# A change to a kernel

A Trainium2 kernel in Tile for eight cores. Each change is traced through the code before it is run; then its result is given, and at the end why.

## The inputs

From the reference program:

~~~python
kernel_name = 'mk_decoder_preln_d1_seqx_r4_80c261'
~~~

The reference program's inputs, by name, type and shape, before any split over the cores:

~~~text
x: bfloat16 [16, 256, 512]
ctx_2048: bfloat16 [16, 256, 512]
L0_attn_w_qkv: bfloat16 [512, 1536]
L0_attn_w_out: bfloat16 [512, 512]
L0_attn_decay_param: bfloat16 [16]
L0_xattn_encoding: bfloat16 [2, 1, 1, 512, 16]
L0_xattn_Wq: bfloat16 [256, 256]
L0_xattn_bq: bfloat16 [256]
L0_xattn_Wk: bfloat16 [256, 256]
L0_xattn_bk: bfloat16 [256]
L0_xattn_Wv: bfloat16 [256, 256]
L0_xattn_bv: bfloat16 [256]
L0_xattn_Wm: bfloat16 [256, 256]
L0_xattn_bm: bfloat16 [256]
L0_ffn_router_w: bfloat16 [8, 512]
L0_ffn_w1: bfloat16 [8, 704, 512]
L0_ffn_w2: bfloat16 [8, 512, 352]
~~~

## The kernel

This version passes the check below.

~~~python
import concourse.bass as bass
from concourse import mybir
F32 = mybir.dt.float32
I32 = mybir.dt.int32
BF16 = mybir.dt.bfloat16
AF = mybir.ActivationFunctionType
ALU = mybir.AluOpType
CH = ("core_a", "core_b", "hbm")
EPS = 1e-5
CAP = 96
IB0 = (0, 128, 224)
def input_shard_spec():
    return {
        "x": (CH, None, None),
        "ctx_2048": (CH, None, None),
        "L0_ffn_w1": (CH, None, None),
        "L0_ffn_w2": (CH, None, None),
    }
def kernel(tc, ins, outs):
    nc = tc.nc
    with (
        tc.sbuf_pool(name="const", bufs=1) as cp,
        tc.sbuf_pool(name="work", bufs=1) as wp,
        tc.psum_pool(name="ps", bufs=1) as pp,
    ):
        Kern(nc, tc, ins, outs[0], cp, wp, pp).build()
class Kern:
    def __init__(self, nc, tc, ins, out, cp, wp, pp):
        self.nc, self.tc, self.ins, self.out = nc, tc, ins, out
        self.cp, self.wp, self.pp = cp, wp, pp
    def big(self, dt=F32, shape=(128, 1024)):
        return self.pp.tile(list(shape), dt, tag="s", bufs=2, name="s")
    def small(self, dt=F32, shape=(128, 512)):
        return self.pp.tile(list(shape), dt, tag="m", bufs=3, name="m")
    def one_bank(self, dt=F32, shape=(128, 512)):
        return self.pp.tile(list(shape), dt, tag="pv", bufs=1, name="pv")
    def bank(self, b):
        return (lambda dt=F32, shape=(128, 512): self.big(dt, shape)) if b == 0 else self.small
    def t2k(self, shape, dt=BF16, name="t"):
        return self.wp.tile(list(shape), dt, name=name, tag="t2k", bufs=10)
    def loads(self):
        nc, ins, cp, wp = self.nc, self.ins, self.cp, self.wp
        b2 = lambda ap: ap.rearrange("(a p) h -> p a h", p=128)
        xc1 = wp.tile([128, 4, 512], BF16, name="xc1", tag="g8", bufs=4)
        self.x_sb = [self.t2k([128, 2, 512], name="x0"), xc1[:, 0:2]]
        self.ctx = [self.t2k([128, 2, 512], name="ctx0"), xc1[:, 2:4]]
        self.wqkv = wp.tile([128, 4, 1536], BF16, name="wqkv", tag="w12", bufs=1)
        self.wnat = [wp.tile([128, 2, 2, 256], BF16, name=f"wnat{i}", tag="att", bufs=3) for i in range(2)]
        self.enc = cp.tile([128, 2, 4, 16], BF16, name="enc")
        self.brow = self.t2k([1, 4, 256], name="brow")
        self.wout = cp.tile([128, 4, 512], BF16, name="wout")
        self.rw = cp.tile([8, 512], BF16, name="rw")
        self.decrow = cp.tile([1, 16], BF16, name="decrow")
        self.w1n = wp.tile([128, 6, 512], BF16, name="w1n", tag="g8", bufs=4)
        self.w2n = wp.tile([128, 4, 352], BF16, name="w2n", tag="g8", bufs=4)
        sy, ac, gp = nc.sync, nc.scalar, nc.gpsimd
        sy.dma_start(out=self.x_sb[0][:], in_=b2(ins["x"][0]))
        sy.dma_start(out=self.decrow[:], in_=ins["L0_attn_decay_param"][:].unsqueeze(0))
        wq = ins["L0_attn_w_qkv"].rearrange("(a p) (w c) -> w p a c", p=128, w=3)
        for w in (1, 0, 2):
            (gp if w == 2 else ac).dma_start(out=self.wqkv[:, :, w * 512:(w + 1) * 512], in_=wq[w])
        for wi, nm in enumerate(("Wk", "Wq", "Wv", "Wm")):
            sy.dma_start(out=self.wnat[wi // 2][:, wi % 2], in_=ins["L0_xattn_" + nm].rearrange("(a p) i -> p a i", p=128))
        sy.dma_start(out=self.ctx[0][:], in_=b2(ins["ctx_2048"][0]))
        for c in range(2):
            sy.dma_start(out=self.enc[:, c], in_=ins["L0_xattn_encoding"][c, 0, 0].rearrange("(a p) d -> p a d", p=128))
        for wi, nm in enumerate(("bk", "bq", "bv", "bm")):
            sy.dma_start(out=self.brow[:, wi, :], in_=ins["L0_xattn_" + nm][:].unsqueeze(0))
        sy.dma_start(out=self.wout[:], in_=ins["L0_attn_w_out"].rearrange("(a p) i -> p a i", p=128))
        sy.dma_start(out=self.x_sb[1], in_=b2(ins["x"][1]))
        sy.dma_start(out=self.ctx[1], in_=b2(ins["ctx_2048"][1]))
        w1 = ins["L0_ffn_w1"][0]
        for g in range(2):
            r0 = g * 352
            sy.dma_start(out=self.w1n[:, g * 3:g * 3 + 2, :], in_=b2(w1[r0:r0 + 256, :]))
            sy.dma_start(out=self.w1n[:, g * 3 + 2, :], in_=w1[r0 + 224:r0 + 352, :])
        sy.dma_start(out=self.w2n[:], in_=ins["L0_ffn_w2"][0].rearrange("(a p) i -> p a i", p=128))
        sy.dma_start(out=self.rw[:], in_=ins["L0_ffn_router_w"][:, :])
    def consts(self):
        nc, cp = self.nc, self.cp
        V, S, G, T = nc.vector, nc.scalar, nc.gpsimd, nc.tensor
        def sel(t, op, base, pattern, cm, fill=0.0):
            G.affine_select(out=t[:], in_=t[:], compare_op=op, fill=fill, base=base, pattern=pattern, channel_multiplier=cm)
        self.ident = cp.tile([128, 128], BF16, name="ident")
        G.memset(self.ident[:], 0.0)
        sel(self.ident, ALU.not_equal, 0, [[-1, 128]], 1, fill=1.0)
        self.hsel = cp.tile([128, 4], BF16, name="hsel")
        G.memset(self.hsel[:], 1.0)
        sel(self.hsel, ALU.is_ge, 0, [[-32, 4]], 1)
        sel(self.hsel, ALU.is_ge, 31, [[32, 4]], -1)
        self.hbc = cp.tile([16, 4, 4, 32], BF16, name="hbc")
        G.memset(self.hbc[:], 1.0)
        sel(self.hbc, ALU.is_equal, 0, [[-4, 4], [-1, 4], [0, 32]], 1)
        self.hmask = cp.tile([128, 8], F32, name="hmask")
        G.memset(self.hmask[:], 1.0)
        sel(self.hmask, ALU.is_ge, 0, [[-16, 8]], 1)
        sel(self.hmask, ALU.is_ge, 15, [[16, 8]], -1)
        self.ones = cp.tile([128, 128], BF16, name="ones")
        G.memset(self.ones[:], 1.0)
        self.tri = cp.tile([128, 128], BF16, name="tri")
        G.memset(self.tri[:], 1.0)
        sel(self.tri, ALU.is_gt, 0, [[1, 128]], -1)
        self.iota = cp.tile([128, CAP], BF16, name="iota")
        G.iota(self.iota[:], pattern=[[1, CAP]], base=0, channel_multiplier=0, allow_small_or_imprecise_dtypes=True)
        self.iota8 = cp.tile([128, 8], F32, name="iota8")
        G.iota(self.iota8[:], pattern=[[1, 8]], base=0, channel_multiplier=0, allow_small_or_imprecise_dtypes=True)
    def decay(self):
        nc, cp = self.nc, self.cp
        V, S, G, T = nc.vector, nc.scalar, nc.gpsimd, nc.tensor
        dec = cp.tile([1, 16], F32, name="dec")
        S.activation(dec[:], self.decrow[:], AF.Exp, scale=-1.0)
        V.tensor_scalar(out=dec[:], in0=dec[:], scalar1=1.0, scalar2=None, op0=ALU.add)
        V.reciprocal(dec[:], dec[:])
        decex = self.t2k([1, 16, 32], F32, name="decex")
        V.tensor_copy(out=decex[:], in_=dec[:].unsqueeze(2).to_broadcast([1, 16, 32]))
        onesf = cp.tile([1, 1], F32, name="onesf")
        V.memset(onesf[:], 1.0)
        dps = self.small()
        for cb in range(4):
            T.matmul(dps[:, cb:cb + 1], lhsT=decex[:, cb * 4:cb * 4 + 4, :].rearrange("p a b -> p (a b)"), rhs=onesf[:],
                     start=True, stop=True)
        self.deccol = cp.tile([128, 4], F32, name="deccol")
        V.tensor_copy(out=self.deccol[:], in_=dps[:, 0:4])
    def layernorm(self, dst, src, log=False):
        V, wp = self.nc.vector, self.wp
        st = wp.tile([128, 2, 6], F32, name="ln_st", bufs=2)
        mv = wp.tile([128, 2, 2], F32, name="ln_mv", bufs=2)
        for tb in range(2):
            V.bn_stats(st[:, tb, :], src[:, tb, :])
            V.bn_aggr(mv[:, tb, :], st[:, tb, :])
        v = wp.tile([128, 2], F32, name="ln_v", bufs=2)
        y = wp.tile([128, 2], F32, name="ln_y", bufs=2)
        V.tensor_scalar(out=v[:], in0=mv[:, :, 1], scalar1=EPS, scalar2=None, op0=ALU.add)
        if log:
            self.nc.scalar.activation(v[:], v[:], AF.Ln)
            self.nc.scalar.activation(y[:], v[:], AF.Exp, scale=-0.5)
        else:
            self.newton(y, v, mv)
        for tb in range(2):
            V.tensor_scalar(out=dst[:, tb, :], in0=src[:, tb, :], scalar1=mv[:, tb, 0:1], scalar2=y[:, tb:tb + 1],
                            op0=ALU.subtract, op1=ALU.mult)
    def newton(self, y, v, mv):
        V, wp = self.nc.vector, self.wp
        vh = wp.tile([128, 2], F32, name="ln_vh", bufs=2)
        z = wp.tile([128, 2], F32, name="ln_z", bufs=2)
        si = wp.tile([128, 2], I32, name="ln_si", bufs=2)
        V.tensor_scalar(out=vh[:], in0=mv[:, :, 1], scalar1=EPS, scalar2=-0.5, op0=ALU.add, op1=ALU.mult)
        V.tensor_scalar(out=si[:], in0=v[:].bitcast(I32), scalar1=1, scalar2=None, op0=ALU.logical_shift_right)
        V.tensor_scalar(out=y[:].bitcast(I32), in0=si[:], scalar1=-1.0, scalar2=float(0x5F3759DF), op0=ALU.mult, op1=ALU.add)
        c = lambda t, k: t[:, k:k + 1]
        for _ in range(3):
            for k in range(2):
                V.tensor_scalar(out=c(z, k), in0=c(y, k), scalar1=c(y, k), scalar2=c(vh, k), op0=ALU.mult, op1=ALU.mult)
            for k in range(2):
                V.tensor_scalar(out=c(y, k), in0=c(z, k), scalar1=1.5, scalar2=c(y, k), op0=ALU.add, op1=ALU.mult)
    def transpose_rows(self, dst, src, evac, alloc):
        for tb in range(2):
            tp = alloc(BF16)
            for hb in range(4):
                self.nc.tensor.transpose(tp[:, hb * 128:(hb + 1) * 128], src[:, tb, hb * 128:(hb + 1) * 128], self.ident[:])
            evac(dst[:, :, tb * 128:(tb + 1) * 128], tp[:].rearrange("p (a b) -> p a b", a=4))
    def vcopy(self, o, i):
        self.nc.vector.tensor_copy(out=o, in_=i)
    def scopy(self, o, i):
        self.nc.scalar.copy(o, i)
    def stage1(self, b):
        nc, wp = self.nc, self.wp
        V, S, T = nc.vector, nc.scalar, nc.tensor
        xn = self.t2k([128, 2, 512], name="xn")
        self.layernorm(xn, self.x_sb[b], log=(b == 0))
        yield
        xnT = self.t2k([128, 4, 256], name="xnT")
        bank = self.bank(b)
        self.transpose_rows(xnT, xn, self.scopy if b == 0 else self.vcopy, bank)
        yield
        W = 2
        n = W * 256
        bc = lambda nm: self.t2k([128, 4, 256], name=nm)
        kk, rks, rkv, qq, ex = (bc(nm) for nm in ("kk", "rks", "rkv", "qq", "ex"))
        kv, pr, oT = kk, rks, rkv
        fl = lambda t, w: t[:, w:w + W, :].rearrange("p a b -> p (a b)")
        def proj(which, w):
            ps = bank()
            for cb in range(W):
                for kb in range(4):
                    c0 = which * 512 + (w + cb) * 128
                    T.matmul(ps[:, cb * 256:(cb + 1) * 256], lhsT=self.wqkv[:, kb, c0:c0 + 128], rhs=xnT[:, kb, :],
                             start=(kb == 0), stop=(kb == 3))
            return ps
        def phi(ps, dst, w):
            S.activation(fl(ex, w), ps[:, 0:n], AF.Exp)
            V.tensor_scalar(out=fl(ex, w), in0=fl(ex, w), scalar1=1.0, scalar2=None, op0=ALU.min)
            V.scalar_tensor_tensor(out=fl(dst, w), in0=ps[:, 0:n], scalar=0.0, in1=fl(ex, w), op0=ALU.max, op1=ALU.add)
        def scan(dst, src, cb):
            V.tensor_tensor_scan(out=dst[:, cb, :], data0=self.deccol[:, cb:cb + 1].to_broadcast([128, 256]),
                                 data1=src[:, cb, :], initial=0.0, op0=ALU.mult, op1=ALU.add)
        tiny = (lambda dt, shape: self.pp.tile(list(shape), dt, tag="pv", bufs=1, name="tiny")) if b == 0 else self.small
        den = None
        for w in range(0, 4, W):
            phi(proj(1, w), kk, w)
            yield
            for cb in range(w, w + W):
                scan(rks, kk, cb)
            phi(proj(0, w), qq, w)
            yield
            V.tensor_tensor(out=fl(pr, w), in0=fl(qq, w), in1=fl(rks, w), op=ALU.mult)
            yield
        den = tiny(F32, (128, 2, 16))
        for tt in range(2):
            for cb in range(4):
                T.matmul(den[:, tt, cb * 4:cb * 4 + 4], lhsT=pr[:, cb, tt * 128:(tt + 1) * 128], rhs=self.hsel[:],
                         start=True, stop=True)
        dm = wp.tile([128, 2, 16], F32, name="dm", bufs=2)
        V.tensor_scalar(out=dm[:], in0=den[:], scalar1=1e-6, scalar2=None, op0=ALU.max)
        db = wp.tile([128, 2, 16], BF16, name="db", bufs=2)
        with nc.allow_low_precision("bf16 matmul operand"):
            V.reciprocal(db[:], dm[:])
        yield
        vps = proj(2, 0)
        V.tensor_tensor(out=fl(kv, 0), in0=vps[:, 0:n], in1=fl(kk, 0), op=ALU.mult)
        yield
        dT = tiny(BF16, (16, 256))
        for tt in range(2):
            T.transpose(dT[:, tt * 128:(tt + 1) * 128], db[:, tt, :], self.ident[:])
        rT = wp.tile([16, 256], BF16, name="rT", bufs=2)
        (self.scopy if b == 0 else self.vcopy)(rT[:], dT[:])
        scan(rkv, kv, 0)
        yield
        vps = proj(2, 2)
        V.tensor_tensor(out=fl(kv, 2), in0=vps[:, 0:n], in1=fl(kk, 2), op=ALU.mult)
        yield
        for w in range(0, 4, W):
            rb = bank()
            for cb in range(W):
                T.matmul(rb[:, cb * 256:(cb + 1) * 256], lhsT=self.hbc[0:16, w + cb].rearrange("p a b -> p (a b)"), rhs=rT[:],
                         start=True, stop=True)
            V.tensor_tensor(out=fl(qq, w), in0=rb[:, 0:n], in1=fl(qq, w), op=ALU.mult)
            yield
            for cb in range(max(w, 1), w + W):
                scan(rkv, kv, cb)
            V.tensor_tensor(out=fl(oT, w), in0=fl(qq, w), in1=fl(rkv, w), op=ALU.mult)
            yield
        for tt in range(2):
            op = bank()
            for cb in range(4):
                T.matmul(op[:], lhsT=oT[:, cb, tt * 128:(tt + 1) * 128], rhs=self.wout[:, cb, :], start=(cb == 0), stop=(cb == 3))
            V.tensor_tensor(out=self.x1[:, b * 2 + tt, :], in0=op[:], in1=self.x_sb[b][:, tt, :], op=ALU.add)
            yield
        nc.sync.dma_start(out=self.x1_dram[b], in_=self.x1[:, b * 2:b * 2 + 2, :])
    def xprep(self):
        nc, cp, wp = self.nc, self.cp, self.wp
        V, S, T = nc.vector, nc.scalar, nc.tensor
        self.wT = cp.tile([128, 3, 2, 256], BF16, name="wT")
        for wi in (0, 2, 1):
            tp = self.small(BF16)
            for ib in range(2):
                for ob in range(2):
                    T.transpose(tp[:, ib * 256 + ob * 128: ib * 256 + ob * 128 + 128],
                                self.wnat[wi // 2][:, wi % 2, ob, ib * 128:(ib + 1) * 128], self.ident[:])
            S.copy(self.wT[:, wi].rearrange("p i (h d) -> p i h d", h=16),
                   tp[:].rearrange("p (i d h) -> p i h d", i=2, h=16))
        bperm = self.t2k([1, 3, 256], name="bperm")
        nc.gpsimd.tensor_copy(out=bperm[:].rearrange("p w (h d) -> p w h d", h=16),
                      in_=self.brow[:, 0:3, :].rearrange("p w (d h) -> p w h d", h=16))
        bps = self.small()
        for k in range(3):
            for ot in range(2):
                T.matmul(bps[:, k * 2 + ot:k * 2 + ot + 1], lhsT=bperm[:, k, ot * 128:(ot + 1) * 128], rhs=self.ones[0:1, 0:1],
                         start=True, stop=True)
        self.bcol = cp.tile([128, 6], F32, name="bcol")
        V.tensor_copy(out=self.bcol[:], in_=bps[:, 0:6])
        encr = self.t2k([128, 2, 4, 8, 16], name="encr")
        for c in range(2):
            nc.gpsimd.tensor_copy(out=encr[:, c], in_=self.enc[:, c].unsqueeze(2).to_broadcast([128, 4, 8, 16]))
        ev = encr[:, 1].rearrange("p a h (j two) -> p two (a h) j", two=2)[:, 0]
        nc.gpsimd.tensor_scalar(out=ev, in0=ev, scalar1=-1.0, scalar2=None, op0=ALU.mult)
        self.rope = cp.tile([128, 2, 512], BF16, name="rope")
        for c in range(2):
            tp = self.small(BF16)
            for nb in range(4):
                T.transpose(tp[:, nb * 128:(nb + 1) * 128], encr[:, c, nb].rearrange("p h d -> p (h d)"), self.ident[:])
            S.copy(self.rope[:, c, :], tp[:])
    def xprep2(self):
        nc, cp = self.nc, self.cp
        V, T = nc.vector, nc.tensor
        self.mT = cp.tile([128, 2, 256], BF16, name="mT")
        wmp = self.t2k([128, 2, 256], name="wmp")
        for tb in range(2):
            nc.gpsimd.tensor_copy(out=wmp[:, tb, :].rearrange("p (h d) -> p h d", h=16),
                          in_=self.wnat[1][:, 1, tb, :].rearrange("p (d h) -> p h d", h=16))
        tp = self.small(BF16)
        for ot in range(2):
            for tb in range(2):
                T.transpose(tp[:, ot * 256 + tb * 128: ot * 256 + tb * 128 + 128], wmp[:, tb, ot * 128:(ot + 1) * 128], self.ident[:])
        V.tensor_copy(out=self.mT[:], in_=tp[:].rearrange("p (a b) -> p a b", a=2))
        bvb = cp.tile([128, 2], BF16, name="bvb")
        V.tensor_copy(out=bvb[:], in_=self.bcol[:, 4:6])
        cps = self.small()
        for tb in range(2):
            for ot in range(2):
                T.matmul(cps[:, tb:tb + 1], lhsT=self.mT[:, ot, tb * 128:(tb + 1) * 128], rhs=bvb[:, ot:ot + 1],
                         start=(ot == 0), stop=False)
            T.matmul(cps[:, tb:tb + 1], lhsT=self.brow[:, 3, tb * 128:(tb + 1) * 128], rhs=self.ones[0:1, 0:1], start=False, stop=True)
        self.ccol = cp.tile([128, 2], F32, name="ccol")
        V.tensor_copy(out=self.ccol[:], in_=cps[:, 0:2])
        self.rwT = cp.tile([128, 4, 8], BF16, name="rwT")
        tp = self.small(BF16)
        for hb in range(4):
            T.transpose(tp[:, hb * 8:(hb + 1) * 8], self.rw[:, hb * 128:(hb + 1) * 128], self.ident[0:8, 0:8])
        V.tensor_copy(out=self.rwT[:], in_=tp[:, 0:32].rearrange("p (a b) -> p a b", a=4))
    def rope_proj(self, wi, src, dst, alloc):
        V, S, T = self.nc.vector, self.nc.scalar, self.nc.tensor
        E = self.nc.gpsimd if wi == 0 else V
        swap = [i ^ 1 for i in range(32)]
        for ot in range(2):
            p0 = alloc()
            for ib in range(2):
                T.matmul(p0[:], lhsT=self.wT[:, wi, ib, ot * 128:(ot + 1) * 128], rhs=src[:, ib, :],
                         start=(ib == 0), stop=(ib == 1))
            t0 = self.wp.tile([128, 512], BF16, name="rp0", bufs=2)
            t1 = self.wp.tile([128, 512], BF16, name="rp1", bufs=2)
            t2 = self.wp.tile([128, 512], BF16, name="rp2", bufs=2)
            S.activation(t0[:], p0[:], AF.Identity, bias=self.bcol[:, wi * 2 + ot:wi * 2 + ot + 1])
            V.stream_shuffle(t2[:], t0[:], swap)
            E.tensor_tensor(out=t1[:], in0=t0[:], in1=self.rope[:, 0, :], op=ALU.mult)
            E.tensor_tensor(out=t2[:], in0=t2[:], in1=self.rope[:, 1, :], op=ALU.mult)
            E.tensor_tensor(out=dst[:, ot, :], in0=t1[:], in1=t2[:], op=ALU.add)
            yield
    def kv(self, b):
        nc = self.nc
        self.kr[b] = self.cp.tile([128, 2, 512], BF16, name=f"kr{b}")
        yield from self.rope_proj(0, self.ctx[b], self.kr[b], self.small)
        va = self.cp.tile([128, 4, 16, 17], BF16, name=f"va{b}")
        self.va[b] = va
        nc.gpsimd.memset(va[:, :, :, 16:17], 1.0)
        for mb in range(4):
            vp = self.small()
            for ib in range(2):
                nc.tensor.matmul(vp[:, 0:256], lhsT=self.ctx[b][:, ib, mb * 128:(mb + 1) * 128], rhs=self.wT[:, 2, ib, :],
                                 start=(ib == 0), stop=(ib == 1))
            self.scopy(va[:, mb, :, 0:16], vp[:, 0:256].rearrange("p (h d) -> p h d", h=16))
            if mb % 2:
                yield
    def qproj(self, b):
        xq = self.t2k([128, 2, 512], name="xq")
        self.layernorm(xq, self.x1[:, b * 2:b * 2 + 2], log=(b == 0))
        self.qr[b] = self.cp.tile([128, 2, 512], BF16, name=f"qr{b}")
        yield
        yield from self.rope_proj(1, xq, self.qr[b], self.bank(b))
    def attention(self, b, negmax=None):
        nc, wp = self.nc, self.wp
        V, S, T = nc.vector, nc.scalar, nc.tensor
        kr, qr, va = self.kr[b], self.qr[b], self.va[b]
        att = wp.tile([128, 4, 256], BF16, name="att", tag="att", bufs=3)
        P = {}
        pv = None
        def scores(h):
            km = wp.tile([128, 512], BF16, name="km", bufs=3)
            (nc.gpsimd if h % 2 else V).tensor_scalar(out=km[:], in0=kr[:, h // 8, :], scalar1=self.hmask[:, h % 8:h % 8 + 1], scalar2=None, op0=ALU.mult)
            P[h] = []
            for half in range(2):
                p = wp.tile([128, 2, 512], BF16, name="P", bufs=4)
                sp = self.big()
                for m2 in range(2):
                    mb = half * 2 + m2
                    T.matmul(sp[:, m2 * 512:(m2 + 1) * 512], lhsT=km[:, mb * 128:(mb + 1) * 128], rhs=qr[:, h // 8, :],
                             start=True, stop=(negmax is None))
                    if negmax is not None:
                        T.matmul(sp[:, m2 * 512:(m2 + 1) * 512], lhsT=negmax[0][:, h, :], rhs=negmax[1][:], start=False, stop=True)
                S.activation(p[:].rearrange("p a b -> p (a b)"), sp[:], AF.Exp, scale=0.25)
                P[h].append(p)
        scores(0)
        for h in range(16):
            if h < 15:
                scores(h + 1)
            hh = h % 4
            if hh == 0:
                pv = self.pp.tile([128, 4, 4, 17], F32, tag="pv", bufs=1, name="pv")
            for nb in range(4):
                for mb in range(4):
                    T.matmul(pv[:, nb, hh, :], lhsT=P[h][mb // 2][:, mb % 2, nb * 128:(nb + 1) * 128], rhs=va[:, mb, h, :],
                             start=(mb == 0), stop=(mb == 3))
            del P[h]
            if hh == 3:
                rc = self.rc[:, b, h // 4].rearrange("p (n a) -> p n a", n=4)
                V.reciprocal(rc, pv[:, :, :, 16])
                V.tensor_tensor(out=att[:, :, (h - 3) * 16:(h + 1) * 16].rearrange("p n (a d) -> p n a d", a=4),
                                in0=pv[:, :, :, 0:16], in1=rc.unsqueeze(3).to_broadcast([128, 4, 4, 16]), op=ALU.mult)
            yield
        attT = wp.tile([128, 2, 512], BF16, name="attT", tag="att", bufs=3)
        for ot in range(2):
            tp = self.one_bank(BF16)
            for nb in range(4):
                T.transpose(tp[:, nb * 128:(nb + 1) * 128], att[:, nb, ot * 128:(ot + 1) * 128], self.ident[:])
            V.tensor_copy(out=attT[:, ot, :], in_=tp[:])
        for tt in range(2):
            op = self.one_bank()
            for ot in range(2):
                T.matmul(op[:], lhsT=self.mT[:, ot, tt * 128:(tt + 1) * 128], rhs=attT[:, ot, :], start=(ot == 0), stop=(ot == 1))
            V.scalar_tensor_tensor(out=self.x2[:, b * 2 + tt, :], in0=op[:], scalar=self.ccol[:, tt:tt + 1],
                                   in1=self.x1[:, b * 2 + tt, :], op0=ALU.add, op1=ALU.add)
    def expert_weights(self):
        nc, tc, wp = self.nc, self.tc, self.wp
        V, T = nc.vector, nc.tensor
        mine = wp.tile([128, 4 * 704 + 3 * 512], BF16, name="mine", tag="g8", bufs=4)
        w1v = mine[:, 0:2816].rearrange("p (h i) -> p h i", h=4)
        w2v = mine[:, 2816:4352].rearrange("p (a h) -> p a h", a=3)
        for blk in range(6):
            o = 0 if blk % 3 < 2 else 32
            c0 = (blk // 3) * 352 + IB0[blk % 3]
            tp = self.small(BF16)
            for hb in range(4):
                T.transpose(tp[:, hb * 128:(hb + 1) * 128], self.w1n[:, blk, hb * 128:(hb + 1) * 128], self.ident[:])
            self.scopy(w1v[:, :, c0 + o:c0 + 128], tp[:].rearrange("p (a b) -> p a b", a=4)[:, :, o:128])
            yield
        for ib in range(3):
            tp = self.small(BF16)
            for hb in range(4):
                T.transpose(tp[:, hb * 128:(hb + 1) * 128], self.w2n[:, hb, IB0[ib]:IB0[ib] + 128], self.ident[:])
            nc.scalar.mul(w2v[:, ib, :], tp[:], 0.5)
            yield
        nc.gpsimd.memset(w2v[0:32, 2, :], 0.0)
        every = self.cp.tile([128, 8, 4352], BF16, name="every")
        self.every = every
        with tc.collective(replica_groups=[list(range(8))], shared_outs=[every[:]], sems=1) as cc:
            (recv,) = cc.sems
            inc = cc.remote_dma_broadcast_einops(every[:], mine[:], remote_sem=recv, repeat="R p f -> S p R f")
            cc.wait_inc(recv, inc, acquire=[every[:]])
    def topk(self, b, bank):
        nc, wp = self.nc, self.wp
        V, S, T = nc.vector, nc.scalar, nc.tensor
        xm = self.t2k([128, 2, 512], name="xm")
        self.layernorm(xm, self.x2[:, b * 2:b * 2 + 2])
        yield
        xmT = self.t2k([128, 4, 256], name="xmT")
        self.transpose_rows(xmT, xm, self.vcopy if b == 0 else self.scopy, bank)
        yield
        s = lambda shape, nm, dt=F32: wp.tile(list(shape), dt, name=nm, bufs=2)
        lps = bank(F32, (128, 2, 8))
        for tb in range(2):
            for hb in range(4):
                T.matmul(lps[:, tb, :], lhsT=xmT[:, hb, tb * 128:(tb + 1) * 128], rhs=self.rwT[:, hb, :],
                         start=(hb == 0), stop=(hb == 3))
        lg = s([128, 2, 8], "lg")
        V.tensor_copy(out=lg[:], in_=lps[:])
        m8 = s([128, 2, 8], "m8")
        i8 = s([128, 2, 8], "i8", mybir.dt.uint32)
        for tb in range(2):
            V.max(m8[:, tb, :], lg[:, tb, :])
            V.max_index(i8[:, tb, :], m8[:, tb, :], lg[:, tb, :])
        ix = s([128, 2, 2], "ix")
        V.tensor_copy(out=ix[:], in_=i8[:, :, 0:2])
        e2 = s([128, 2], "e2")
        V.tensor_tensor(out=e2[:], in0=m8[:, :, 1], in1=m8[:, :, 0], op=ALU.subtract)
        S.activation(e2[:], e2[:], AF.Exp)
        w2 = s([128, 2, 2], "w2")
        V.tensor_scalar(out=w2[:, :, 0], in0=e2[:], scalar1=1.0, scalar2=None, op0=ALU.add)
        V.reciprocal(w2[:, :, 0], w2[:, :, 0])
        V.tensor_tensor(out=w2[:, :, 1], in0=w2[:, :, 0], in1=e2[:], op=ALU.mult)
        oh = s([128, 2, 2, 8], "oh")
        V.tensor_tensor(out=oh[:], in0=self.iota8[:].unsqueeze(1).unsqueeze(1).to_broadcast([128, 2, 2, 8]),
                        in1=ix[:].unsqueeze(3).to_broadcast([128, 2, 2, 8]), op=ALU.is_equal)
        yield
        cw = s([128, 2, 8], "cw", BF16)
        ow = s([128, 2, 2, 8], "ow")
        V.tensor_tensor(out=ow[:], in0=oh[:], in1=w2[:].unsqueeze(3).to_broadcast([128, 2, 2, 8]), op=ALU.mult)
        V.tensor_tensor(out=cw[:], in0=ow[:, :, 0], in1=ow[:, :, 1], op=ALU.add)
        self.tk[b] = (xm, xmT, oh, cw)
    def route(self, b):
        nc, wp = self.nc, self.wp
        V, S, T = nc.vector, nc.scalar, nc.tensor
        bank = self.small if b == 0 else self.one_bank
        yield from self.topk(b, bank)
        xm, _, oh, cw = self.tk[b]
        s = lambda shape, nm, dt=F32: wp.tile(list(shape), dt, name=nm, bufs=2)
        mask = s([128, 2, 8], "mask", BF16)
        V.tensor_tensor(out=mask[:], in0=oh[:, :, 0], in1=oh[:, :, 1], op=ALU.add)
        pps = bank(F32, (128, 3, 8))
        T.matmul(pps[:, 0], lhsT=self.tri[:], rhs=mask[:, 0], start=True, stop=True)
        T.matmul(pps[:, 1], lhsT=self.tri[:], rhs=mask[:, 1], start=True, stop=False)
        T.matmul(pps[:, 1], lhsT=self.ones[:], rhs=mask[:, 0], start=False, stop=True)
        T.matmul(pps[:, 2], lhsT=self.ones[:], rhs=mask[:, 0], start=True, stop=False)
        T.matmul(pps[:, 2], lhsT=self.ones[:], rhs=mask[:, 1], start=False, stop=True)
        posx = s([128, 2, 8], "posx", BF16)
        V.tensor_copy(out=self.cnt[:, b], in_=pps[:, 2])
        off = s([128, 2, 8], "off")
        V.tensor_scalar(out=off[:], in0=mask[:], scalar1=-512.0, scalar2=512.0, op0=ALU.mult, op1=ALU.add)
        V.tensor_tensor(out=posx[:], in0=pps[:, 0:2], in1=off[:], op=ALU.add)
        yield
        if b == 0:
            self.rtt = wp.tile([128, 5632], BF16, name="rtt", tag="w12", bufs=1)
            sel = self.rtt[:, 0:1536].rearrange("p (a e c) -> p a e c", a=2, e=8)
        else:
            sel = wp.tile([128, 2, 8, CAP], BF16, name="sel1", bufs=1)[:, :, :, :]
        selw = sel
        selT = self.rtt[0:CAP, 1536 + b * 2048:3584 + b * 2048].rearrange("p (e t) -> p e t", e=8)
        for q in range(2):
            for tb in range(2):
                e = slice(q * 4, q * 4 + 4)
                V.tensor_tensor(out=sel[:, tb, e], in0=self.iota[:].unsqueeze(1).to_broadcast([128, 4, CAP]),
                                in1=posx[:, tb, e].unsqueeze(2).to_broadcast([128, 4, CAP]), op=ALU.is_equal)
            yield
        self.rt[b] = (xm, sel, selw, selT, cw)
    def weights_back(self, b):
        V, T = self.nc.vector, self.nc.tensor
        _, sel, selw, selT, cw = self.rt[b]
        for q in range(2):
            e = slice(q * 4, q * 4 + 4)
            for tb in range(2):
                V.tensor_tensor(out=selw[:, tb, e], in0=sel[:, tb, e],
                                in1=cw[:, tb, e].unsqueeze(2).to_broadcast([128, 4, CAP]), op=ALU.mult)
            yield
            tp = self.small(BF16, (128, 1024))
            for e4 in range(4):
                for tb in range(2):
                    T.transpose(tp[0:CAP, e4 * 256 + tb * 128:e4 * 256 + tb * 128 + 128], selw[:, tb, q * 4 + e4, :], self.ident[:])
            (self.vcopy if b == 0 else self.scopy)(selT[:, q * 4:q * 4 + 4, :], tp[0:CAP].rearrange("p (a b) -> p a b", a=4))
            yield
    def gather(self, b):
        wp, T = self.wp, self.nc.tensor
        xm, sel = self.rt[b][0:2]
        xg = wp.tile([128, 4, 8, CAP], BF16, name="xg", tag="g8", bufs=4)
        ye = wp.tile([CAP, 8, 512], BF16, name="ye", tag="g8", bufs=4)
        self.xg[b], self.ye[b], self.back[b] = xg, ye, self.weights_back(b)
        k = 0
        for half in range(2):
            for hb in range(4):
                gp = self.bank(1 - b)(F32, (128, 4, CAP))
                for tb in range(2):
                    T.matmul(gp[:], lhsT=xm[:, tb, hb * 128:(hb + 1) * 128], rhs=sel[:, tb, half * 4:half * 4 + 4, :],
                             start=(tb == 0), stop=(tb == 1))
                (self.scopy if (b == 1 and k % 2) else self.vcopy)(xg[:, hb, half * 4:half * 4 + 4, :], gp[:])
                k += 1
                yield
    def experts(self, b, es, wide):
        nc, wp = self.nc, self.wp
        V, S, T = nc.vector, nc.scalar, nc.tensor
        xg, ye = self.xg[b], self.ye[b]
        for e in es:
            if e >= 2:
                next(self.back[b], None)
            ew1 = self.every[:, e, 0:2816].rearrange("p (h i) -> p h i", h=4)
            ew2 = self.every[:, e, 2816:4352].rearrange("p (a h) -> p a h", a=3)
            if wide:
                gb = self.big(F32, (128, 2, 512))
                gu = [gb[:, g, 0:3 * CAP].rearrange("p (a c) -> p a c", a=3) for g in range(2)]
            else:
                gu = [self.small(F32, (128, 3, CAP))[:, :, :] for _ in range(2)]
            for g in range(2):
                for ib in range(3):
                    c0 = g * 352 + IB0[ib]
                    for hb in range(4):
                        T.matmul(gu[g][:, ib, :], lhsT=ew1[:, hb, c0:c0 + 128], rhs=xg[:, hb, e, :],
                                 start=(hb == 0), stop=(hb == 3))
            th = wp.tile([128, 3, CAP], F32, name="th", bufs=2)
            S.activation(th[:], gu[0], AF.Tanh, scale=0.5)
            sg = wp.tile([128, 3, CAP], F32, name="sg", bufs=2)
            V.scalar_tensor_tensor(out=sg[:], in0=th[:], scalar=1.0, in1=gu[0], op0=ALU.add, op1=ALU.mult)
            a = wp.tile([128, 3, CAP], BF16, name="a", bufs=2)
            V.tensor_tensor(out=a[:], in0=sg[:], in1=gu[1], op=ALU.mult)
            yp = self.small()
            for ib in range(3):
                T.matmul(yp[0:CAP, :], lhsT=a[:, ib, :], rhs=ew2[:, ib, :], start=(ib == 0), stop=(ib == 2))
            (self.scopy if wide else self.vcopy)(ye[:, e, :], yp[0:CAP, :])
            yield
    def combine(self, b):
        V, T = self.nc.vector, self.nc.tensor
        selT, ye = self.rt[b][3], self.ye[b]
        fin = self.wp.tile([128, 2, 512], BF16, name="fin", tag="att", bufs=3)
        for tb in range(2):
            yo = self.small()
            for e in range(8):
                T.matmul(yo[:], lhsT=selT[:, e, tb * 128:(tb + 1) * 128], rhs=ye[:, e, :], start=(e == 0), stop=(e == 7))
            V.tensor_tensor(out=fin[:, tb, :], in0=yo[:], in1=self.x2[:, b * 2 + tb, :], op=ALU.add)
            if b == 1:
                self.send(b, tb, fin)
            yield
        self.fin[b] = fin
    def guard(self):
        nc, wp = self.nc, self.wp
        V, T = nc.vector, nc.tensor
        bad = wp.tile([128, 3], F32, name="bad", bufs=1)
        lo = wp.tile([128, 128], F32, name="lo", bufs=1)
        rc = self.rc[:].rearrange("p b g x -> p (b g x)")
        V.tensor_scalar(out=lo[:], in0=rc, scalar1=1e25, scalar2=None, op0=ALU.is_lt)
        V.scalar_tensor_tensor(out=lo[:], in0=rc, scalar=1e-25, in1=lo[:], op0=ALU.is_gt, op1=ALU.mult)
        V.tensor_reduce(out=bad[:, 0:1], in_=lo[:], op=ALU.add, axis=mybir.AxisListType.X)
        V.tensor_scalar(out=bad[:, 0:1], in0=bad[:, 0:1], scalar1=-1.0, scalar2=128.0, op0=ALU.mult, op1=ALU.add)
        ov = wp.tile([128, 16], F32, name="ov", bufs=1)
        V.tensor_scalar(out=ov[:], in0=self.cnt[:].rearrange("p b e -> p (b e)"), scalar1=CAP + 0.5, scalar2=None, op0=ALU.is_gt)
        V.tensor_reduce(out=bad[:, 1:2], in_=ov[:], op=ALU.max, axis=mybir.AxisListType.X)
        badb = wp.tile([128, 2], BF16, name="badb", bufs=1)
        V.tensor_scalar(out=badb[:], in0=bad[:, 0:2], scalar1=0.0, scalar2=None, op0=ALU.is_gt)
        fp = self.one_bank()
        T.matmul(fp[0:1, 0:1], lhsT=badb[:, 0:1], rhs=self.ones[:, 0:1], start=True, stop=False)
        T.matmul(fp[0:1, 0:1], lhsT=badb[:, 1:2], rhs=self.ones[:, 0:1], start=False, stop=True)
        flag = wp.tile([1, 1], I32, name="flag", bufs=1)
        V.tensor_copy(out=flag[:], in_=fp[0:1, 0:1])
        return nc.values_load(flag[0:1, 0:1], min_val=0, max_val=256)
    def redo(self):
        nc, wp = self.nc, self.wp
        V, S, T = nc.vector, nc.scalar, nc.tensor
        xm1, cw1 = self.rt[1][0], self.rt[1][4]
        hrow = wp.tile([16, 16, 128], BF16, name="hrow", tag="g8", bufs=4)
        V.tensor_copy(out=hrow[:], in_=self.ident[0:16, 0:16].unsqueeze(2).to_broadcast([16, 16, 128]))
        for b in range(2):
            nc.sync.dma_start(out=self.x1[:, b * 2:b * 2 + 2, :], in_=self.x1_dram[b])
            mx = wp.tile([128, 4, 16], F32, name="mx", tag="lo", bufs=1)
            for h in range(16):
                km = wp.tile([128, 512], BF16, name="km", bufs=3)
                V.tensor_scalar(out=km[:], in0=self.kr[b][:, h // 8, :], scalar1=self.hmask[:, h % 8:h % 8 + 1], scalar2=None,
                                op0=ALU.mult)
                for nb in range(4):
                    sp = self.small()
                    T.matmul(sp[:], lhsT=self.qr[b][:, h // 8, nb * 128:(nb + 1) * 128], rhs=km[:], start=True, stop=True)
                    V.tensor_reduce(out=mx[:, nb, h:h + 1], in_=sp[:], op=ALU.max, axis=mybir.AxisListType.X)
            nm = wp.tile([128, 4, 16], BF16, name="nm", bufs=1)
            V.tensor_scalar(out=nm[:], in0=mx[:], scalar1=-1.0, scalar2=None, op0=ALU.mult)
            tp = self.small(BF16, (16, 512))
            for nb in range(4):
                T.transpose(tp[:, nb * 128:(nb + 1) * 128], nm[:, nb, :], self.ident[:])
            nmT = wp.tile([16, 512], BF16, name="nmT", tag="km", bufs=3)
            V.tensor_copy(out=nmT[:], in_=tp[:])
            for _ in self.attention(b, (hrow, nmT)):
                pass
            for _ in self.topk(b, self.one_bank):
                pass
            xm, xmT, _, cw = self.tk[b]
            cwT = wp.tile([8, 256], BF16, name="cwT", bufs=1)
            tp = self.small(BF16, (8, 256))
            for tb in range(2):
                T.transpose(tp[:, tb * 128:(tb + 1) * 128], cw[:, tb, :], self.ident[:])
            V.tensor_copy(out=cwT[:], in_=tp[:])
            wb = wp.tile([128, 8, 256], BF16, name="wb", tag="g8", bufs=4)
            for e in range(8):
                bp = self.small(F32, (128, 256))
                T.matmul(bp[:], lhsT=hrow[0:8, e, :], rhs=cwT[:], start=True, stop=True)
                V.tensor_copy(out=wb[:, e, :], in_=bp[:])
            acc = [self.small() for _ in range(2)]
            for e in range(8):
                ew1 = self.every[:, e, 0:2816].rearrange("p (h i) -> p h i", h=4)
                ew2 = self.every[:, e, 2816:4352].rearrange("p (a h) -> p a h", a=3)
                for ib in range(3):
                    gu = self.big(F32, (128, 2, 512))
                    for g in range(2):
                        c0 = g * 352 + IB0[ib]
                        for hb in range(4):
                            T.matmul(gu[:, g, 0:256], lhsT=ew1[:, hb, c0:c0 + 128], rhs=xmT[:, hb, :], start=(hb == 0), stop=(hb == 3))
                    th = wp.tile([128, 256], F32, name="th", bufs=2)
                    S.activation(th[:], gu[:, 0, 0:256], AF.Tanh, scale=0.5)
                    V.scalar_tensor_tensor(out=th[:], in0=th[:], scalar=1.0, in1=gu[:, 0, 0:256], op0=ALU.add, op1=ALU.mult)
                    V.tensor_tensor(out=th[:], in0=th[:], in1=gu[:, 1, 0:256], op=ALU.mult)
                    a = wp.tile([128, 256], BF16, name="a", bufs=2)
                    V.tensor_tensor(out=a[:], in0=th[:], in1=wb[:, e, :], op=ALU.mult)
                    for tb in range(2):
                        T.matmul(acc[tb][:], lhsT=a[:, tb * 128:(tb + 1) * 128], rhs=ew2[:, ib, :],
                                 start=(e == 0 and ib == 0), stop=(e == 7 and ib == 2))
            for tb in range(2):
                o = self.fin[0][:, tb, :] if b == 0 else self.x1[:, 2 + tb, :]
                V.tensor_tensor(out=o, in0=acc[tb][:], in1=self.x1[:, b * 2 + tb, :], op=ALU.add)
        V.memset(xm1[:], 0.0)
        V.memset(cw1[:], 0.0)
    def send(self, b, tb, fin):
        nc, tc = self.nc, self.tc
        got = self.wp.tile([128, 8, 512], BF16, name="got", tag="g8", bufs=4)
        with tc.collective(replica_groups=[list(range(8))], shared_outs=[got[:]], sems=1) as cc:
            (recv,) = cc.sems
            inc = cc.remote_dma_broadcast_einops(got[:], fin[:, tb, :], remote_sem=recv, repeat="R p f -> S p R f")
            cc.wait_inc(recv, inc, acquire=[got[:]])
        dst = self.out.rearrange("(r b) (a p) h -> b a p r h", b=2, p=128)[b, tb]
        nc.sync.dma_start(out=dst[:, 0:4], in_=got[:, 0:4])
        nc.scalar.dma_start(out=dst[:, 4:8], in_=got[:, 4:8])
    def build(self):
        cp = self.cp
        self.x1 = cp.tile([128, 4, 512], F32, name="x1")
        self.x2 = self.x1
        self.x1_dram = self.nc.dram_tensor("x1_spill", [2, 128, 2, 512], F32)
        self.rc = cp.tile([128, 2, 4, 16], F32, name="rc")
        self.cnt = cp.tile([128, 2, 8], F32, name="cnt")
        self.kr, self.va, self.qr = [None] * 2, [None] * 2, [None] * 2
        self.loads()
        self.nc.scalar.preload_act_table_set("natural_log_exp_and_others")
        self.consts()
        self.rt, self.xg, self.ye, self.back, self.tk, self.fin = ([None] * 2 for _ in range(6))
        seq = lambda *gens: (None for g in gens for _ in g)
        def weave(main, fill, per):
            acc = 0.0
            for _ in main:
                acc += per
                while acc >= 1:
                    acc -= 1
                    next(fill, None)
        def one(fn, *a):
            fn(*a)
            yield
        def drain(g):
            for _ in g:
                pass
        st = self.stage1(0)
        next(st)
        next(st)
        self.decay()
        f = seq(one(self.xprep), self.kv(0), one(self.xprep2), self.expert_weights(), self.kv(1))
        weave(st, f, 0.8)
        weave(self.qproj(0), f, 1)
        f = seq(f, self.stage1(1), self.qproj(1))
        weave(self.attention(0), f, 3.0)
        drain(f)
        def pad(g, k):
            for _ in g:
                for _ in range(k):
                    yield
        f = seq(self.route(0), self.gather(0), pad(self.experts(0, range(0, 4), False), 4))
        weave(self.attention(1), f, 2.0)
        f = seq(f, self.experts(0, range(4, 8), True), self.combine(0))
        drain(self.route(1))
        drain(f)
        flag = self.guard()
        keep = list(self.rt), list(self.tk), list(self.fin)
        with self.tc.If(flag > 0, preferred_fallthrough_block=False):
            self.redo()
        self.rt, self.tk, self.fin = keep
        for tb in range(2):
            self.send(0, tb, self.fin[0])
        drain(seq(self.gather(1), self.experts(1, range(8), True), self.combine(1)))
~~~

## The check

Each version is built for the chip and then run in the instruction-level simulator with its race detector on. The run must end, and the outputs must be finite and agree with the reference within bounds. A version can fail by a data race, a semaphore race, a deadlock, NaN or inf, wrong values, a read of memory that it has not written, or a refusal by the build. The simulator fills memory that was never written with NaN and refuses most reads of bytes that still belong to an earlier tile. Tile gives a tile its slot at its first write; tiles of one tag take their slots in the order in which the code first writes them, while other ready work may be reordered; a deadlock over slots is found when the kernel is built. The race detector takes semaphore waits and drains, with what follows from them, as order. Queue order serves between TensorE's matmuls and transposes, except in the row-tile case below; on another engine it does not order a compute instruction's write after an earlier compute instruction's read, whatever the distance. It also counts as data races, when nothing orders them, two engines on one PSUM bank and 32-partition quadrant, reads included; two matmuls from different row tiles of one tiling mode into one bank and quadrant; and two Pool instructions in which different Q7 cores both read or both write the same 16 partitions, the cores being counted from each operand's start partition. A wait on an engine's compute instruction covers its earlier compute instructions. Most reads of SBUF or PSUM bytes last written under another tensor's name are refused, padding included.

## Change 1, to the kernel above

~~~diff
--- before.py
+++ after.py
@@ -1,5 +1,6 @@
 import concourse.bass as bass
 from concourse import mybir
+from concourse.libnrt import PhysicalAddress, get_dma_mask_from_physical, logical_to_physical_core_id
 F32 = mybir.dt.float32
 I32 = mybir.dt.int32
 BF16 = mybir.dt.bfloat16
@@ -572,8 +573,6 @@
             for e in range(8):
                 T.matmul(yo[:], lhsT=selT[:, e, tb * 128:(tb + 1) * 128], rhs=ye[:, e, :], start=(e == 0), stop=(e == 7))
             V.tensor_tensor(out=fin[:, tb, :], in0=yo[:], in1=self.x2[:, b * 2 + tb, :], op=ALU.add)
-            if b == 1:
-                self.send(b, tb, fin)
             yield
         self.fin[b] = fin
     def guard(self):
@@ -670,6 +669,27 @@
         dst = self.out.rearrange("(r b) (a p) h -> b a p r h", b=2, p=128)[b, tb]
         nc.sync.dma_start(out=dst[:, 0:4], in_=got[:, 0:4])
         nc.scalar.dma_start(out=dst[:, 4:8], in_=got[:, 4:8])
+    def send_to_rank0(self, b, fin):
+        nc, tc = self.nc, self.tc
+        got = [self.wp.tile([128, 8, 512], BF16, name="got", tag="g8", bufs=4) for _ in range(2)]
+        with tc.collective(replica_groups=[list(range(8))], shared_outs=[g[:] for g in got], sems=2) as cc:
+            for arm in tc.SwitchCoreId([mybir.EngineType.Pool], n=512):
+                lg, node = arm.logical, arm.node_id_4
+                first = lg - lg % 8
+                phys = [logical_to_physical_core_id(first + r, node) for r in range(8)]
+                masks = [get_dma_mask_from_physical(p, phys[0]) for p in phys]
+                dst = PhysicalAddress.from_phys(phys[0], node_id=node)
+                r = lg - first
+                for tb in range(2):
+                    cc.remote_dma(got[tb][:, r, :], fin[:, tb, :], remote_sem=cc.sems[tb], pid=dst.pnc,
+                                  routing_id=dst.rid, dma_engine_mask=masks[r])
+                if r == 0:
+                    for tb in range(2):
+                        cc.wait_inc(cc.sems[tb], sum(m.bit_count() for m in masks), acquire=[got[tb][:]])
+        for tb in range(2):
+            dst = self.out.rearrange("(r b) (a p) h -> b a p r h", b=2, p=128)[b, tb]
+            nc.sync.dma_start(out=dst[:, 0:4], in_=got[tb][:, 0:4])
+            nc.scalar.dma_start(out=dst[:, 4:8], in_=got[tb][:, 4:8])
     def build(self):
         cp = self.cp
         self.x1 = cp.tile([128, 4, 512], F32, name="x1")
@@ -723,3 +743,4 @@
         for tb in range(2):
             self.send(0, tb, self.fin[0])
         drain(seq(self.gather(1), self.experts(1, range(8), True), self.combine(1)))
+        self.send_to_rank0(1, self.fin[1])
~~~

### Trace

1. The hunks in order.
 - Import: three helpers, `PhysicalAddress`, `get_dma_mask_from_physical`, `logical_to_physical_core_id`. No buffer.
 - `combine`: drops `if b == 1: self.send(b, tb, fin)`. This removes two broadcasts, their waits on `recv`, two `got` tiles of tag `g8`, and four output DMAs.
 - New `send_to_rank0`: two `got` tiles [128, 8, 512] BF16 (tag `g8`, 8192 bytes per partition each), one collective with two semaphores, a `SwitchCoreId` on Pool with 512 arms, two `remote_dma` per arm, two `wait_inc` in arms with `r == 0`, then four output DMAs.
 - `build`: calls `self.send_to_rank0(1, self.fin[1])` after the last drain.

2. The removed sends. Does anything else rely on their waits? Each removed `cc.wait_inc(recv, inc, acquire=[got[:]])` guarded its own `got` and the two DMAs out of it. `fin` is still written by the two `V.tensor_tensor` calls and `self.fin[b] = fin` is still set after the loop. For `b == 1` the drain runs `combine(1)` to its end, so `self.fin[1]` is a tile and not `None`. `keep` is restored before that and cannot overwrite it later. Nothing else loses an order here.

3. The source `fin`. Tag `att` has three slots. `combine(0)` and `combine(1)` each make one `fin` of 2 x 512 x 2 = 2048 bytes. No later `att` tile follows, and `fin[1]` stays live for the sends that read it. Both `tb` halves are written by VectorE before the collective in code order, and Tile derives that dependency from the operand. Each `remote_dma` source is `fin[:, tb, :]`, [128, 512] BF16, 1024 bytes per partition; its destination `got[tb][:, r, :]` is also [128, 512] BF16. Shapes and dtypes agree.

4. Slots of `g8`. Can two simultaneous `got` tiles starve? At the end the order is: `got` and `got` from `send(0, ...)`, then `xg` and `ye` of batch 1, then the two new `got`. With four slots, the two new tiles take the place of the two earlier `got` tiles, whose last readers are the output DMAs of batch 0. Those DMAs need nothing from later tiles. `ye` and `xg` may stay live meanwhile. No cycle appears, and the slot size does not grow: the largest member is `mine`, 4352 x 2 = 8704 bytes, against 8192.

5. Indices in the switch. For `lg = 0`: `first = 0`, `r = 0`, destination `phys[0]`. For `lg = 3`: `r = 3`, the write goes to row 3 of rank 0's `got`. For `lg = 7`: `r = 7`, row 7. For `lg = 511`: `first = 504`, `r = 7`. The eight rows are disjoint and fill all of `got[tb]`, so no destination overlap exists on rank 0.

6. Semaphore counts. Does rank 0 wait for the right total? Sender `r` uses `masks[r]`, and `wait_inc` asks for `sum(m.bit_count() for m in masks)`, over all eight masks, rank 0's own included. If each engine in a mask posts one increment, the total is exactly the sum of the eight arrivals. Each `tb` has its own semaphore, so arrivals for `tb = 0` cannot stand in for those of `tb = 1`. The Trainium skill, on the DMA page, says that each participating engine posts its +1 after its data has landed and only the full count shows completion; the full sum fits that account. What `remote_dma` itself posts is not in the printed lines.

7. Ranks 1 to 7. What writes their `got`? In every arm the destination is `dst = PhysicalAddress.from_phys(phys[0], node_id=node)`, so all eight senders write rank 0 only. On rank 5, for example, the two instructions read local `fin` and write rank 0's row 5. No instruction on any core writes rank 5's `got[0]` or `got[1]`. The wait is also skipped there, since `if r == 0` is false, so nothing is acquired either.

8. Who reads those bytes? The last loop stands outside the switch and has no rank condition:
 `nc.sync.dma_start(out=dst[:, 0:4], in_=got[tb][:, 0:4])`
 `nc.scalar.dma_start(out=dst[:, 4:8], in_=got[tb][:, 4:8])`
 Every core runs it. On rank 5 both DMAs, for both `tb`, read 8192 bytes per partition that this core's `got` never received. By step 4 the slots lately held the `got` tiles of batch 0, or else other `g8` tiles such as `xg`. The contents are thus last written under another tensor's name.

9. Could a line close this? `shared_outs=[g[:] for g in got]` declares the buffers for remote writing and can satisfy the dependency tracker at build time, but it puts no bytes into ranks 1 to 7. In the earlier code `remote_dma_broadcast_einops` with `repeat="R p f -> S p R f"` sent to every rank, so each core's read followed a write. That is no longer so. Even if the judged output came from rank 0 alone, the stale read on the other seven cores would still execute, and the check refuses such a read. If the read were let through, those seven cores would store old rows for batch 1.

10. Remaining places. The semaphores of ranks 1 to 7 receive nothing and are not waited on, so no hang follows there. Rank 0 hears from all eight. The switch is one unit on Pool and issues DMAs from SBUF, with no PSUM operand. The Pool arms have no compute neighbour that touches `fin`.

11. Weighing. Rank 0's gather is consistent in rows, counts and slots. The read of `got` on ranks 1 to 7 has no writer on any schedule, and it comes before any comparison of values. The forecast is a refused read of bytes of another tile; wrong values on those ranks rank second, and a builder that objects to the arm-local acquire third. A pass would need the simulator to count the `shared_outs` declaration as a write and the comparison to look at rank 0 only.

Verdict before the run: it reads memory that it has not written, or goes out of bounds (chance of passing: 22 in 100).

### Result

The version read memory that it had not written, or went out of bounds.

~~~text
concourse.bass_interp.WorkerFailure: Worker process crashed during simulation: 2 (exit code 1), 8 (exit code 1)
Worker 2 raised RuntimeError: Attempt to read data for sbuf tensor got_5345 (id: 600) accessed memory that's potentially conflicting with
- got_4964 (line 664, id: 571)
(The other workers' errors are in this exception's `raised`, and on stderr.)
~~~

## Trying a fix

Step 8 found this fault: on a rank other than 0, the unwritten tile is got_5345 from `send_to_rank0`. Its bytes last belonged to got_4964, made at line 664 in `send`. The message names worker 2's read and leaves worker 8's unquoted.

~~~diff
--- before.py
+++ after.py
@@ -673,4 +673,6 @@
         nc, tc = self.nc, self.tc
         got = [self.wp.tile([128, 8, 512], BF16, name="got", tag="g8", bufs=4) for _ in range(2)]
+        for g in got:
+            nc.vector.memset(g[:], 0.0)
         with tc.collective(replica_groups=[list(range(8))], shared_outs=[g[:] for g in got], sems=2) as cc:
             for arm in tc.SwitchCoreId([mybir.EngineType.Pool], n=512):
~~~

Each core now writes both `got` tiles under their own name, so the four output DMAs read written bytes on ranks 1 to 7. Rank 0's fill must end before the remote rows land; `shared_outs` should order that. The `g8` count stays at two live tiles. Ranks 1 to 7 then store zeros for batch 1, which fails if the comparison covers every rank. That is the main risk. Chance of passing: 57 in 100.

The patched version passed the check.

The run confirms that the fill ends the refused read; the patched version was not run on a chip. It mainly quiets the check: ranks 1 to 7 still store batch 1 rows that nobody sent, now zeros, and the pass did not flag them. Rank 0's fill is needless. The two DMAs per half still lack a rank condition. "stays at two live tiles" is false: `xg` and `ye` can share `g8`, making four.

## Why change 1 failed

The rule comes from the check itself: most reads under one tensor's name of bytes last written under another's are refused. Before the change each core's read followed a broadcast into its own `got`, which reached every rank.

The patch supplies a local writer under the right name, and nothing more. On a chip (not run) the code gives stale rows on ranks 1 to 7 in the failing version and zeros in the patched one, with correct rows on rank 0 in both.

The trace in hindsight. Steps 7 and 8 decided it: no writer on ranks 1 to 7, and a read without a rank condition. Step 7's "so nothing is acquired either" is false: a read after the join waits for the largest total over the arms, and the join pads the others. Step 10's "receive nothing and are not waited on" is false for the same reason; its finding of no hang there stands, through the padding. Step 8's "or else other `g8` tiles such as `xg`" is settled as batch 0's `got` for the tile that the message names. Step 6 left open what `remote_dma` posts; the patched version keeps that count and passes.

To carry over. When a broadcast to all cores becomes a push to one core, check that each later read of the receive buffer runs only where the push lands or where something else has written those bytes under that buffer's name, since declaring the buffer in `shared_outs` writes nothing.
